# A change to a kernel

A Trainium2 kernel in Tile for eight cores. Each change is traced through the code before it is run; then its result is given, and at the end why.

## The inputs

From the reference program:

~~~python
kernel_name = 'mk_adaln_d1_jaxref_r8_efa4a6'
~~~

The reference program's inputs, by name, type and shape, before any split over the cores:

~~~text
L0_attn_x: bfloat16 [2, 1024, 256]
L0_attn_g_norm: bfloat16 [256]
L0_attn_Wq: bfloat16 [256, 2048]
L0_attn_Wkv: bfloat16 [256, 256]
L0_attn_Wout: bfloat16 [2048, 256]
L0_attn_g_out: bfloat16 [256]
L0_ffn_router_w: bfloat16 [8, 256]
L0_ffn_w1: bfloat16 [8, 352, 256]
L0_ffn_w2: bfloat16 [8, 256, 176]
L0_c: bfloat16 [2, 256]
L0_wmod: bfloat16 [256, 1536]
~~~

## The kernel

This version passes the check below.

~~~python
import concourse.tile as tile
import concourse.bass as bass
from concourse import mybir
from concourse.masks import make_identity
BF = mybir.dt.bfloat16
F16 = mybir.dt.float16
F32 = mybir.dt.float32
U32 = mybir.dt.uint32
AF = mybir.ActivationFunctionType
OP = mybir.AluOpType
AX = mybir.AxisListType
ET = mybir.EngineType
_ALL = ("core_a", "core_b", "hbm")
GROUPS = [list(range(8))]
def input_shard_spec():
    return {
        "L0_attn_x": (None, _ALL, None),
        "L0_ffn_w1": (_ALL, None, None),
        "L0_ffn_w2": (_ALL, None, None),
    }
def kernel(tc, ins, outs):
    nc = tc.nc
    from contextlib import ExitStack
    with ExitStack() as ctx:
        sb = ctx.enter_context(tc.sbuf_pool(name="sb", bufs=1))
        wk = ctx.enter_context(tc.sbuf_pool(name="wk", bufs=2))
        dram = ctx.enter_context(tc.tile_pool(name="dram", bufs=1, space=bass.MemoryType.DRAM))
        psS = ctx.enter_context(tc.psum_pool(name="psS", bufs=3))
        psO = ctx.enter_context(tc.psum_pool(name="psO", bufs=2))
        psM = ctx.enter_context(tc.psum_pool(name="psM", bufs=3))
        modd = dram.tile([4, 2, 256], F32, name="modd")
        every = [sb.tile([128, 8, 258], F16, name=f"every{b}") for b in range(2)]
        W1 = sb.tile([128, 4, 1408], BF, name="W1")
        W2d = dram.tile([8, 2, 88, 256], BF, name="W2d")
        fall = [sb.tile([128, 8, 258], BF, name="fall0")]
        fhalf = [sb.tile([64, 8, 256], BF, name=f"fhalf{i}") for i in range(2)]
        fslow = [sb.tile([128, 8, 256], BF, name=f"fslow{b}") for b in range(2)]
        cc = ctx.enter_context(tc.collective(
            replica_groups=GROUPS, sems=9,
            shared_outs=[every[0][:], every[1][:], W1[:], W2d[:], fall[0][:], *(t[:] for t in fhalf), fslow[0][:], fslow[1][:]]))
        _body(tc, nc, ins, outs[0], sb, wk, psS, psO, psM, every, W1, W2d, modd, fall, fhalf, fslow, cc)
def _body(tc, nc, ins, out, sb, wk, psS, psO, psM, every, W1, W2d, modd, fall, fhalf, fslow, cc):
    from contextlib import ExitStack
    order = ExitStack()
    order.enter_context(tc.manual_schedule(engines={ET.PE, ET.Activation, ET.DVE, ET.Pool, ET.SP}))
    x_d, wmod_d, c_d = ins["L0_attn_x"], ins["L0_wmod"], ins["L0_c"]
    V, S, G, PE = nc.vector, nc.scalar, nc.gpsimd, nc.tensor
    def pm(shape, dt=F32, name="pm"):
        return psM.tile(shape, dt, tag="pm", name=name)
    def pS(shape, dt=F32, name="s"):
        return psS.tile(shape, dt, tag="s", name=name)
    def pO(shape, dt=F32, name="o"):
        return psO.tile(shape, dt, tag="o", name=name)
    x = sb.tile([128, 2, 256], BF, name="x")
    cT = sb.tile([128, 2, 2], BF, name="cT")
    nc.sync.dma_start(out=x[:, 0, :], in_=x_d[0])
    nc.sync.dma_start(out=cT[:], in_=c_d.rearrange("b (k p) -> p b k", p=128))
    wm0 = sb.tile([128, 2, 512], BF, name="wm0")
    wmr = wmod_d.rearrange("(k p) n -> p k n", p=128)
    nc.sync.dma_start(out=wm0[:, :, 256:512], in_=wmr[:, :, 256:512])
    nc.sync.dma_start(out=wm0[:, :, 0:256], in_=wmr[:, :, 0:256])
    nc.sync.dma_start(out=x[:, 1, :], in_=x_d[1])
    gn = sb.tile([128, 2], BF, name="gn")
    nc.sync.dma_start(out=gn[:], in_=ins["L0_attn_g_norm"].rearrange("(k p) -> p k", p=128))
    wkv = sb.tile([128, 2, 256], BF, name="wkv")
    nc.sync.dma_start(out=wkv[:], in_=ins["L0_attn_Wkv"].rearrange("(k p) n -> p k n", p=128))
    wq = sb.tile([128, 2, 2048], BF, name="wq")
    wqr = ins["L0_attn_Wq"].rearrange("(k p) n -> p k n", p=128)
    for cols in (slice(0, 512), slice(512, 1024), slice(1024, 2048)):
        nc.sync.dma_start(out=wq[:, :, cols], in_=wqr[:, :, cols])
    w1o = sb.tile([88, 4, 256], BF, name="w1o")
    nc.sync.dma_start(out=w1o[:], in_=ins["L0_ffn_w1"][0].rearrange("(t p) c -> p t c", p=88))
    w2o = sb.tile([128, 2, 176], BF, name="w2o")
    nc.sync.dma_start(out=w2o[:], in_=ins["L0_ffn_w2"][0].rearrange("(t p) c -> p t c", p=128))
    rw8 = sb.tile([8, 256], BF, name="rw8")
    nc.sync.dma_start(out=rw8[:], in_=ins["L0_ffn_router_w"][:, :])
    go = sb.tile([128, 2], BF, name="go")
    nc.sync.dma_start(out=go[:], in_=ins["L0_attn_g_out"].rearrange("(k p) -> p k", p=128))
    dz = sb.tile([128, 512], BF, name="dz")
    V.memset(dz[:], 0.0)
    mhalf = sb.tile([128, 4], F32, name="mhalf")
    V.memset(mhalf[:], -0.5)
    send = [sb.tile([128, 258], F16, name=f"send{b}") for b in range(2)]
    for b in range(2):
        V.memset(send[b][:, 256:258], 1.0)
    cen = sb.tile([128, 2, 256], F16, name="cen")
    V.memset(cen[:], -1.0 / 256)
    warm = sb.tile([128, 1], F32, name="warm")
    S.activation(out=warm[:], in_=dz[:, 0:1], func=AF.Tanh)
    idb = sb.tile([128, 128], BF, name="idb")
    make_identity(nc, idb[:])
    idh = sb.tile([128, 128], F16, name="idh")
    V.tensor_copy(idh[:], idb[:])
    iota8 = sb.tile([128, 8], F32, name="iota8")
    G.iota(iota8[:], [[1, 8]], base=0, channel_multiplier=0, allow_small_or_imprecise_dtypes=True)
    ones = sb.tile([128, 1], BF, name="ones")
    V.memset(ones[:], 1.0)
    dps = pS([128, 512], name="dummy")
    def dummies(n, w=512):
        for _ in range(n):
            PE.matmul(dps[:, 0:w], dz[:, 0:128], dz[:, 0:w], start=True, stop=True)
    dummies(6)
    def stats(src, name):
        st = sb.tile([128, 6], F32, name="st_" + name)
        V.bn_stats(st[:], src)
        mv = sb.tile([128, 2], F32, name="mv_" + name)
        V.bn_aggr(mv[:], st[:])
        return mv
    def rsq(out_ap, src, eps):
        n = src.shape[-1]
        e = wk.tile([128, n], F32, name="rsq_e", bufs=6)
        V.tensor_scalar(e[:], src, eps, None, OP.add)
        G.tensor_tensor(out_ap, e[:], mhalf[:, 0:n], OP.pow)
    r1 = [sb.tile([128, 1], F32, name=f"r1_{b}") for b in range(2)]
    def x_stats(b):
        st = sb.tile([128, 6], F32, name=f"st_h1_{b}")
        V.bn_stats(st[:], x[:, b, :])
        return st
    def x_aggr(b, st):
        mv = sb.tile([128, 2], F32, name=f"mv_h1_{b}")
        V.bn_aggr(mv[:], st[:])
        rsq(r1[b][:], mv[:, 1:2], 1e-5)
        return mv
    th = sb.tile([128, 2, 2], F32, name="th")
    S.activation(out=th[:], in_=cT[:], func=AF.Tanh, scale=0.5)
    chc = sb.tile([128, 2, 2], F32, name="chc")
    G.tensor_scalar(chc[:], cT[:], 0.5, None, OP.mult)
    mv0 = x_aggr(0, x_stats(0))
    sc = sb.tile([128, 2, 2], F16, name="sc")
    V.scalar_tensor_tensor(sc[:], th[:], 1.0, chc[:], OP.add, OP.mult)
    for k in range(2):
        V.tensor_scalar(cen[:, k, k * 128:(k + 1) * 128], idb[:], -1.0 / 256, None, OP.add)
    mc = sb.tile([128, 2, 2, 2], F32, name="mc")
    for v in range(2):
        colp = pO([128, 2, 2], name="colp")
        for k in range(2):
            for kc in range(2):
                c0 = (256, 0)[v] + 128 * k
                PE.matmul(colp[:, k, :], wm0[:, kc, c0:c0 + 128], sc[:, :, kc], start=(k == 0 and kc == 0),
                          stop=(k == 1 and kc == 1), skip_group_check=True)
        mc_in = colp
        if v == 0:
            dummies(6, 128)
            V.tensor_scalar(mc[:, 0], mc_in[:], 1.0, None, OP.add)
        else:
            sa_in = mc_in
    xnT = [[sb.tile([128, 128], F16, name=f"xnT{b}{k}") for k in range(2)] for b in range(2)]
    hT0 = [[sb.tile([128, 128], F16, name=f"hT0{b}{k}") for k in range(2)] for b in range(2)]
    zf = [sb.tile([128, 256], F16, name=f"zf{b}") for b in range(2)]
    epsk = [sb.tile([128, 1], F32, name=f"epsk{b}") for b in range(2)]
    epsq = [sb.tile([128, 1], F32, name=f"epsq{b}") for b in range(2)]
    r2 = [sb.tile([128, 1], F32, name=f"r2_{b}") for b in range(2)]
    gnf = sb.tile([128, 2], F32, name="gnf")
    def z_op(b, mv):
        V.tensor_scalar(zf[b][:], x[:, b, :], mv[:, 0:1], r1[b][:], OP.subtract, OP.mult)
    def zT_mm(b, alloc):
        tp = [alloc([128, 128], F16, name="zT_ps") for _ in range(2)]
        for k in range(2):
            PE.transpose(tp[k][:], zf[b][:, k * 128:(k + 1) * 128], idh[:])
        return tp
    def hT_evac(b, tp):
        S.activation(out=hT0[b][0][:], in_=tp[0][:], func=AF.Identity, scale=mc[:, 0, 0, b:b + 1],
                     bias=mc[:, 1, 0, b:b + 1])
        V.tensor_scalar(hT0[b][1][:], tp[1][:], mc[:, 0, 1, b:b + 1], mc[:, 1, 1, b:b + 1], OP.mult, OP.add)
    def cen_mm(b):
        dp = [pm([128, 128], name="cen_ps") for _ in range(2)]
        for ko in range(2):
            for kc in range(2):
                PE.matmul(dp[ko][:], cen[:, kc, ko * 128:(ko + 1) * 128], hT0[b][kc][:],
                          start=(kc == 0), stop=(kc == 1))
        return dp
    def xnT_evac(b, dp):
        S.activation(out=xnT[b][0][:], in_=dp[0][:], func=AF.Copy, scale=gnf[:, 0:1])
        V.tensor_scalar(xnT[b][1][:], dp[1][:], gnf[:, 1:2], None, OP.mult)
    sv = [sb.tile([128, 2, 128], BF, name=f"sv{b}") for b in range(2)]
    def sv_op(b, dp):
        for k in range(2):
            S.activation(out=sv[b][:, k, :], in_=dp[k][:], func=AF.Square)
    def var_mm(b, alloc):
        vp = alloc([128, 1], name="var_ps")
        for k in range(2):
            PE.matmul(vp[:], sv[b][:, k, :], ones[:], start=(k == 0), stop=(k == 1))
        return vp
    def h_stats(b, vp):
        e = sb.tile([128, 1], F32, name=f"e_h2_{b}")
        V.tensor_scalar(e[:], vp[:], 1.0 / 256, 1e-5, OP.mult, OP.add)
        G.tensor_tensor(r2[b][:], e[:], mhalf[:, 0:1], OP.pow)
        V.tensor_scalar(epsk[b][:], e[:], 6.25e-14, None, OP.mult)
        V.tensor_scalar(epsq[b][:], e[:], 2.0 ** -12 * 1e-12, None, OP.mult)
    KV = [None, None]
    RK = [sb.tile([128, 1], F32, name=f"rk{b}") for b in range(2)]
    ssk = [sb.tile([128, 1], F32, name=f"ssk{b}") for b in range(2)]
    kn = [sb.tile([128, 128], F16, name=f"kn{b}") for b in range(2)]
    def kv_mm(b):
        KV[b] = pm([128, 256], name="kv_ps")
        for k in range(2):
            PE.matmul(KV[b][:], xnT[b][k][:], wkv[:, k, :], start=(k == 0), stop=(k == 1))
        sqk = sb.tile([128, 128], F32, name=f"sqk{b}")
        S.activation(out=sqk[:], in_=KV[b][:, 0:128], func=AF.Square, scale=0.25, accum_out=ssk[b][:])
    def v_op(b):
        V.tensor_scalar(send[b][:, 128:256], KV[b][:, 128:256], r2[b][:], None, OP.mult)
    ok = sb.tile([128, 48], F32, name="ok")
    def k_check(b):
        V.scalar_tensor_tensor(send[b][:, 257:258], ssk[b][:], RK[b][:], RK[b][:], OP.mult, OP.mult)
    def q_check(b, j, ss, r):
        c = ok[:, 16 * b + 4 * j:16 * b + 4 * j + 4]
        G.tensor_tensor(c, ss, r, OP.mult)
        G.tensor_tensor(c, c, r, OP.mult)
    def kn_op(b):
        V.tensor_scalar(kn[b][:], KV[b][:, 0:128], RK[b][:], None, OP.mult)
    def kT_op(b):
        kt = pm([128, 128], F16, name="kT_ps")
        PE.transpose(kt[:], kn[b][:], idh[:])
        V.tensor_copy(send[b][:, 0:128], kt[:])
    def head_send(b):
        cc.remote_dma_broadcast_einops(every[b][:], send[b][:], remote_sem=cc.sems[b], repeat="R p f -> S p R f")
        cc.wait_inc(cc.sems[b], 16, acquire=[every[b][:]])
    qT = [[sb.tile([128, 4, 128], F16, name=f"qT{b}{j}") for j in range(4)] for b in range(2)]
    def q_mm(b, j, alloc):
        qp = alloc([128, 4, 128], name="q_ps")
        for k in range(2):
            PE.matmul(qp[:], xnT[b][k][:], wq[:, k, j * 512:(j + 1) * 512], start=(k == 0), stop=(k == 1))
        return qp
    def q_rest(b, j, qp):
        sq = wk.tile([128, 4, 128], F32, name="sq")
        S.activation(out=sq[:], in_=qp[:], func=AF.Square, scale=0.25)
        yield
        yield
        ss = wk.tile([128, 4], F32, name="ss", bufs=4)
        V.tensor_reduce(ss[:], sq[:], axis=AX.X, op=OP.add)
        yield
        r = wk.tile([128, 4], F32, name="rq", bufs=4)
        rsq(r[:], ss[:], epsq[b][:])
        yield
        yield
        yield
        yield
        qn = wk.tile([128, 4, 128], F16, name="qn", bufs=3)
        V.tensor_tensor(qn[:], qp[:], r[:].unsqueeze(2).to_broadcast([128, 4, 128]), OP.mult)
        yield
        yield
        tp = pm([128, 4, 128], F16, name="qT_ps")
        for h in range(4):
            PE.transpose(tp[:, h, :], qn[:, h, :], idh[:])
        yield
        V.tensor_copy(qT[b][j][:], tp[:])
        q_check(b, j, ss[:], r[:])
        yield
    def q_chunk(b, j):
        qp = q_mm(b, j, pm)
        yield
        yield from q_rest(b, j, qp)
    def run(g, n=99):
        for _ in range(n):
            if next(g, 0) == 0:
                return
    z_op(0, mv0)
    tp0 = zT_mm(0, pm)
    dummies(4, 128)
    V.tensor_copy(mc[:, 1], sa_in[:])
    V.tensor_copy(gnf[:], gn[:])
    hT_evac(0, tp0)
    st1 = x_stats(1)
    dummies(1, 256)
    dp0 = cen_mm(0)
    xnT_evac(0, dp0)
    mv1 = x_aggr(1, st1)
    sv_op(0, dp0)
    kv_mm(0)
    vp0 = var_mm(0, pS)
    q0 = q_mm(0, 0, pO)
    h_stats(0, vp0)
    ss = sb.tile([128, 4], F32, name="ss0")
    sq = sb.tile([128, 4, 128], F32, name="sq0")
    rq = sb.tile([128, 4], F32, name="rq0")
    qn = sb.tile([128, 4, 128], F16, name="qn0")
    for h in range(4):
        S.activation(out=sq[:, h, :], in_=q0[:, h, :], func=AF.Square, scale=0.25, accum_out=ss[:, h:h + 1])
    rsq(RK[0][:], ssk[0][:], epsk[0][:])
    z_op(1, mv1)
    v_op(0)
    rsq(rq[:, 0:2], ss[:, 0:2], epsq[0][:])
    kn_op(0)
    k_check(0)
    tp1 = zT_mm(1, pS)
    rsq(rq[:, 2:4], ss[:, 2:4], epsq[0][:])
    kT_op(0)
    head_send(0)
    q1 = q_mm(0, 1, pO)
    wm1 = sb.tile([128, 2, 1024], BF, name="wm1")
    V.memset(wm1[0:1, 0, 0:1], 0.0)
    nc.sync.dma_start(out=wm1[:], in_=wmr[:, :, 512:1536])
    w1t = sb.tile([128, 2, 352], BF, name="w1t")
    w2t = sb.tile([88, 2, 256], BF, name="w2t")
    W2 = sb.tile([128, 11, 256], BF, name="W2")
    rwT = sb.tile([128, 2, 8], BF, name="rwT")
    p1 = pm([128, 2, 352], BF, name="w1_ps")
    for k in range(2):
        for t in range(4):
            PE.transpose(p1[:, k, t * 88:(t + 1) * 88], w1o[:, t, k * 128:(k + 1) * 128], idb[0:88, 0:88])
    def q0_norm(i):
        V.tensor_tensor(qn[:, 2 * i:2 * i + 2, :], q0[:, 2 * i:2 * i + 2, :],
                        rq[:, 2 * i:2 * i + 2].unsqueeze(2).to_broadcast([128, 2, 128]), OP.mult)
        qt0 = pm([128, 2, 128], F16, name="qT_ps")
        for h in range(2):
            PE.transpose(qt0[:, h, :], qn[:, 2 * i + h, :], idh[:])
        return qt0
    q1r = q_rest(0, 1, q1)
    run(q1r, 1)
    qt0 = q0_norm(0)
    hT_evac(1, tp1)
    V.tensor_copy(qT[0][0][:, 0:2, :], qt0[:])
    S.activation(out=w1t[:], in_=p1[:], func=AF.Copy)
    dp1 = cen_mm(1)
    xnT_evac(1, dp1)
    sv_op(1, dp1)
    qt0 = q0_norm(1)
    q_check(0, 0, ss[:], rq[:])
    V.tensor_copy(qT[0][0][:, 2:4, :], qt0[:])
    p2 = pm([88, 2, 256], BF, name="w2_ps")
    for t in range(2):
        for hh_ in range(2):
            PE.transpose(p2[:, t, hh_ * 128:(hh_ + 1) * 128], w2o[:, hh_, t * 88:(t + 1) * 88], idb[:])
    vp1 = var_mm(1, pS)
    kv_mm(1)
    S.activation(out=w2t[:], in_=p2[:], func=AF.Copy)
    h_stats(1, vp1)
    rt = pm([128, 2, 8], BF, name="rw_ps")
    for k in range(2):
        PE.transpose(rt[:, k, :], rw8[:, k * 128:(k + 1) * 128], idb[0:8, 0:8])
    S.activation(out=rwT[:], in_=rt[:], func=AF.Copy)
    run(q1r, 4)
    def head_b():
        rsq(RK[1][:], ssk[1][:], epsk[1][:])
        yield
        yield
        v_op(1)
        k_check(1)
        yield
        kn_op(1)
        yield
        yield
        yield
        kt = pm([128, 128], F16, name="kT_ps")
        PE.transpose(kt[:], kn[1][:], idh[:])
        yield
        yield
        V.tensor_copy(send[1][:, 0:128], kt[:])
        head_send(1)
        V.tensor_copy(wo[0:1, 0, 0:1], send[1][0:1, 0:1])
        nc.sync.dma_start(out=wo[:], in_=ins["L0_attn_Wout"].rearrange("(k p) n -> p k n", p=128))
        yield
    wo = sb.tile([128, 16, 256], BF, name="wo")
    W2g = sb.tile([128, 11, 256], F16, name="W2g")
    def w2_scale():
        for m in range(11):
            G.tensor_tensor(W2g[:, m, :], W2[:, m, :], GB[:, 1, :], OP.mult)
            yield
    MR = sb.tile([128, 4, 2, 256], F32, name="MR")
    G1, GB, SB, CB = (MR[:, v, :, :] for v in range(4))
    def mod_late():
        col = pm([128, 4, 2, 2], name="col")
        mms = [(v, k, kc) for v in range(4) for k in range(2) for kc in range(2)]
        for v, k, kc in mms:
            c0 = (0, 768, 256, 512)[v] + 128 * k
            PE.matmul(col[:, v, :, k], wm1[:, kc, c0:c0 + 128], sc[:, :, kc],
                      start=((v, k, kc) == mms[0]), stop=((v, k, kc) == mms[-1]), skip_group_check=True)
            if k == 1 and kc == 1 and v in (0, 1, 2):
                yield
        yield
        yield
        f = sb.tile([128, 4, 2, 2], F32, name="fs_f")
        u = sb.tile([128, 2, 2, 2], F32, name="fs_u")
        V.tensor_scalar(u[:], col[:, 0:2], -0.25, 0.25, OP.max, OP.min)
        s = sb.tile([128, 2, 2, 2], F32, name="fs_s")
        V.tensor_scalar(s[:], col[:, 0:2], 0.0, 0.5, OP.is_ge, OP.mult)
        V.tensor_tensor(u[:], col[:, 0:2], u[:], OP.subtract)
        V.tensor_copy(f[:, 2, :, :], col[:, 2, :, :])
        V.tensor_scalar(f[:, 3, :, :], col[:, 3, :, :], 1.0, None, OP.add)
        yield
        V.scalar_tensor_tensor(f[:, 0:2], s[:], -0.25, u[:], OP.add, OP.add)
        yield
        V.tensor_tensor(f[:, 0, :, :], f[:, 0, :, :], go[:].unsqueeze(1).to_broadcast([128, 2, 2]), OP.mult)
        yield
        hi = sb.tile([128, 16], F16, name="fs_hi")
        V.tensor_copy(hi[:], f[:].rearrange("p v b k -> p (v b k)"))
        yield
        lo = sb.tile([128, 16], F16, name="fs_lo")
        V.tensor_tensor(lo[:], f[:].rearrange("p v b k -> p (v b k)"), hi[:], OP.subtract)
        yield
        yield
        m = pm([16, 128], name="m1")
        PE.matmul(m[:], hi[:], idh[:], start=True, stop=False)
        PE.matmul(m[:], lo[:], idh[:], start=False, stop=True)
        yield
        rows = sb.tile([16, 128], F32, name="rows")
        V.tensor_copy(rows[:], m[:])
        nc.sync.dma_start(out=modd[:].rearrange("v b (k c) -> (v b k) c", k=2), in_=rows[:])
        nc.sync.dma_start(out=MR[:], in_=modd[:].unsqueeze(0).to_broadcast([128, 4, 2, 256]))
        yield
    def expert_send():
        cc.remote_dma_broadcast_einops(
            W1[:].rearrange("p a (r i) -> p a r i", r=8), w1t[:].rearrange("p k (a i) -> p (k a) i", a=2),
            remote_sem=cc.sems[2], repeat="R p a i -> S p a R i")
        yield
        cc.remote_dma_broadcast_einops(
            W2d[:], w2t[:], remote_sem=cc.sems[3], repeat="R p t h -> S R t p h")
        cc.wait_inc(cc.sems[2], 16, acquire=[W1[:]])
        yield
    def w2_load():
        cc.wait_inc(cc.sems[3], 16, acquire=[W2d[:]])
        nc.sync.dma_start(out=W2[:], in_=W2d[:].rearrange("r t p h -> (r t p) h").rearrange("(q m) h -> q m h", m=11))
        yield
    OT = [sb.tile([128, 16, 128], F16, name=f"OT{b}") for b in range(2)]
    Y = [None, None]
    def outproj(b, heads):
        for h in heads:
            PE.matmul(Y[b][:], OT[b][:, h, :], wo[:, h, :], start=(h == 0), stop=(h == 15))
    def group_norm(g, o, on):
        i = 2 * (g % 2)
        rl = wk.tile([128, 2, 1], F32, name="rl")
        V.reciprocal(rl[:], o[:, :, 128:129])
        V.tensor_tensor(on[:, i:i + 2, :], o[:, :, 0:128], rl[:].to_broadcast([128, 2, 128]), OP.mult)
    def group_post(b, g, o, on):
        yield
        group_norm(g, o, on)
        yield
        if g % 2 == 0 and not (b == 1 and g == 6):
            return
        hs_ = range(4) if g != 7 or b == 0 else range(2, 4)
        if b == 1 and g == 6:
            hs_ = range(2)
        yield
        if not (b == 1 and g >= 6):
            yield
        tp = pm([128, len(hs_), 128], F16, name="oT_ps")
        for a, h in enumerate(hs_):
            PE.transpose(tp[:, a, :], on[:, h, :], idh[:])
        yield
        h0 = 4 * (g // 2) + hs_[0]
        V.tensor_copy(OT[b][:, h0:h0 + len(hs_), :], tp[:])
        yield
    X1 = sb.tile([128, 2, 256], F32, name="X1")
    hT = [sb.tile([128, 2, 128], F16, name=f"hT{b}") for b in range(2)]
    wr = [sb.tile([128, 128], BF, name=f"wr{b}") for b in range(2)]
    W1v = W1[:].rearrange("p a (q m) -> p a m q", m=11)
    def post_ln(b):
        y = Y[b]
        mv = stats(y[:], f"o1_{b}")
        r = sb.tile([128, 1], F32, name=f"ro1_{b}")
        rsq(r[:], mv[:, 1:2], 1e-5)
        t = wk.tile([128, 256], F32, name="t_o")
        V.scalar_tensor_tensor(t[:], y[:], mv[:, 0:1], G1[:, b, :], OP.subtract, OP.mult)
        yield
        yield
        V.scalar_tensor_tensor(X1[:, b, :], t[:], r[:], x[:, b, :], OP.mult, OP.add)
        mv2 = stats(X1[:, b, :], f"o2_{b}")
        rr = sb.tile([128, 1], F32, name=f"ro2_{b}")
        rsq(rr[:], mv2[:, 1:2], 1e-5)
        t2 = wk.tile([128, 256], F32, name="t_o2")
        V.scalar_tensor_tensor(t2[:], X1[:, b, :], mv2[:, 0:1], CB[:, b, :], OP.subtract, OP.mult)
        yield
        yield
        h = wk.tile([128, 256], F16, name="h_o")
        V.scalar_tensor_tensor(h[:], t2[:], rr[:], SB[:, b, :], OP.mult, OP.add)
        yield
        yield
        yield
        tp = [pm([128, 128], F16, name=f"hT_ps{k}") for k in range(2)]
        for k in range(2):
            PE.transpose(tp[k][:], h[:, k * 128:(k + 1) * 128], idh[:])
        S.activation(out=hT[b][:, 0, :], in_=tp[0][:], func=AF.Copy)
        V.tensor_copy(hT[b][:, 1, :], tp[1][:])
        yield
        yield
    def router(b, scale=0.25):
        lp = pm([128, 8], name="lg_ps")
        for k in range(2):
            PE.matmul(lp[:], hT[b][:, k, :], rwT[:, k, :], start=(k == 0), stop=(k == 1))
        yield
        m8 = wk.tile([128, 8], F32, name="m8")
        i8 = wk.tile([128, 8], U32, name="i8")
        V.max_with_indices(m8[:], i8[:], lp[:])
        d = wk.tile([128, 1], F32, name="dlt")
        V.tensor_tensor(d[:], m8[:, 0:1], m8[:, 1:2], OP.subtract)
        e = wk.tile([128, 2, 8], F32, name="e12")
        V.tensor_tensor(e[:], iota8[:].unsqueeze(1).to_broadcast([128, 2, 8]),
                        i8[:, 0:2].unsqueeze(2).to_broadcast([128, 2, 8]), OP.is_equal)
        tt = wk.tile([128, 1], F32, name="tt")
        S.activation(out=tt[:], in_=d[:], func=AF.Tanh, scale=0.5)
        yield
        ed = wk.tile([128, 8], F32, name="ed")
        V.tensor_tensor(ed[:], e[:, 0, :], e[:, 1, :], OP.subtract)
        es = wk.tile([128, 8], F32, name="es")
        V.tensor_tensor(es[:], e[:, 0, :], e[:, 1, :], OP.add)
        yield
        wx = wk.tile([128, 8, 16], F16, name="wx")
        V.scalar_tensor_tensor(wx[:], ed[:].unsqueeze(2).to_broadcast([128, 8, 16]), tt[:],
                               es[:].unsqueeze(2).to_broadcast([128, 8, 16]), OP.mult, OP.add)
        yield
        yield
        wp = pm([128, 128], F16, name="wT_ps")
        PE.transpose(wp[:], wx[:].rearrange("p e i -> p (e i)"), idh[:])
        yield
        V.tensor_scalar(wr[b][:], wp[:], scale, None, OP.mult)
        ready.append(b)
        yield
    ready = []
    act = [sb.tile([128, 11, 128], BF, name=f"act{b}") for b in range(2)]
    def moe_a_mm(j0, c):
        gu = pm([128, 2, 2, 128], name="gu_ps")
        for a in range(2):
            for i in range(c):
                for k in range(2):
                    PE.matmul(gu[:, a, i, :], W1v[:, 2 * k + a, j0 + i], hT[0][:, k, :],
                              start=(k == 0 and i == 0 and a == 0), stop=(k == 1 and i == c - 1 and a == 1),
                              skip_group_check=True)
        return gu
    def moe_a_evac(c, gu):
        t = wk.tile([128, 2, 128], F32, name="ta", bufs=3)
        S.activation(out=t[:, 0:c, :], in_=gu[:, 0, 0:c, :], func=AF.Tanh, scale=0.5)
        ub = wk.tile([128, 2, 128], BF, name="uba", bufs=6)
        S.activation(out=ub[:, 0:c, :], in_=gu[:, 1, 0:c, :], func=AF.Copy)
        return t, ub
    def moe_a_gate(c, gu):
        s1 = wk.tile([128, 2, 128], BF, name="sa_", bufs=6)
        S.activation(out=s1[:, 0:c, :], in_=gu[:, 0, 0:c, :], func=AF.Silu)
        return s1
    def moe_a_up(c, gu):
        ub = wk.tile([128, 2, 128], BF, name="uba", bufs=6)
        S.activation(out=ub[:, 0:c, :], in_=gu[:, 1, 0:c, :], func=AF.Copy, scale=2.0)
        return ub
    def moe_a_silu(c, gu):
        return moe_a_gate(c, gu), moe_a_up(c, gu)
    def moe_a_s(c, gu, t):
        s1 = wk.tile([128, 2, 128], BF, name="sa_", bufs=6)
        V.scalar_tensor_tensor(s1[:, 0:c, :], t[:, 0:c, :], 1.0, gu[:, 0, 0:c, :], OP.add, OP.mult)
        return s1
    def w_bc(b, n):
        return wr[b][:].unsqueeze(1).to_broadcast([128, n, 128])
    def moe_a_act(j0, c, s1, ub):
        u1 = wk.tile([128, 2, 128], BF, name="ua_", bufs=3)
        G.tensor_tensor(u1[:, 0:c, :], ub[:, 0:c, :], w_bc(0, c), OP.mult)
        G.tensor_tensor(act[0][:, j0:j0 + c, :], s1[:, 0:c, :], u1[:, 0:c, :], OP.mult)
    half = []
    def moe_a_pairs(js):
        for j0 in js:
            gu = moe_a_mm(j0, 2)
            yield
            t, ub = moe_a_evac(2, gu)
            yield
            half.append((j0, 2, moe_a_s(2, gu, t), ub))
            yield
    def moe_a_products():
        for _ in range(3):
            while not (half and ready):
                yield
            moe_a_act(*half.pop(0))
            yield
    CH = [(0, 4), (4, 4), (8, 3)]
    def moe_half(b, a, m0, n, dst):
        for i in range(n):
            for k in range(2):
                PE.matmul(dst[:, i, :], W1v[:, 2 * k + a, m0 + i], hT[b][:, k, :],
                          start=(k == 0 and i == 0), stop=(k == 1 and i == n - 1), skip_group_check=True)
    def moe_silu(m0, n, alloc):
        gp = alloc([128, 4, 128], name="g_ps")
        moe_half(1, 0, m0, n, gp)
        s1 = wk.tile([128, 4, 128], BF, name="s1", bufs=3)
        S.activation(out=s1[:, 0:n, :], in_=gp[:, 0:n, :], func=AF.Silu)
        return s1
    def moe_g(b, m0, n, alloc):
        gp = alloc([128, 4, 128], name="g_ps")
        moe_half(b, 0, m0, n, gp)
        t = wk.tile([128, 4, 128], F32, name="mt", bufs=3)
        S.activation(out=t[:, 0:n, :], in_=gp[:, 0:n, :], func=AF.Tanh, scale=0.5)
        return gp, t
    def moe_u(b, m0, n, alloc):
        up = alloc([128, 4, 128], name="u_ps")
        moe_half(b, 1, m0, n, up)
        ub = wk.tile([128, 4, 128], BF, name="ub", bufs=3)
        S.activation(out=ub[:, 0:n, :], in_=up[:, 0:n, :], func=AF.Copy)
        return ub
    def moe_s(m0, n, gp, t):
        s1 = wk.tile([128, 4, 128], BF, name="s1", bufs=3)
        V.scalar_tensor_tensor(s1[:, 0:n, :], t[:, 0:n, :], 1.0, gp[:, 0:n, :], OP.add, OP.mult)
        return s1
    def moe_m(m0, n, s1, ub):
        m1 = wk.tile([128, 4, 128], BF, name="m1_", bufs=3)
        V.tensor_tensor(m1[:, 0:n, :], s1[:, 0:n, :], ub[:, 0:n, :], OP.mult)
        return m1
    def down_mm(b, y2, m0, n):
        w = W2g if b else W2
        for m in range(m0, m0 + n):
            PE.matmul(y2[:], act[b][:, m, :], w[:, m, :], start=(m == 0), stop=(m == 10))
    fins = [sb.tile([128, 258], BF, name="fin0")]
    def guard():
        for b in range(2):
            V.tensor_copy(ok[:, 32 + 8 * b:40 + 8 * b], every[b][:, :, 257])
            yield
        V.tensor_scalar(ok[:], ok[:], 4.0, None, OP.is_le)
        yield
        V.memset(fins[0][:, 257:258], 0.0)
        V.tensor_reduce(fins[0][:, 256:257], ok[:], axis=AX.X, op=OP.min)
        yield
    def fin_send(b, fin, dst, sem):
        cc.remote_dma_broadcast_einops(dst[:], fin[:], remote_sem=sem, repeat="R p f -> S p R f")
        cc.wait_inc(sem, 16, acquire=[dst[:]])
        nc.sync.dma_start(out=out[b].rearrange("(r p) c -> p r c", p=128), in_=dst[:, :, 0:256])
    def fin_op(b, y2):
        fh = sb.tile([128, 256], BF, name="finh")
        for i in range(2):
            rows = slice(64 * i, 64 * i + 64)
            V.tensor_tensor(fh[rows, :], y2[rows, :], X1[rows, b, :], OP.add)
            sem = cc.sems[5 if i == 0 else 8]
            cc.remote_dma_broadcast_einops(fhalf[i][:], fh[rows, :], remote_sem=sem, repeat="R p f -> S p R f")
            cc.wait_inc(sem, 16, acquire=[fhalf[i][:]])
        for i in range(2):
            nc.sync.dma_start(out=out[b].rearrange("(r i p) c -> i p r c", i=2, p=64)[i], in_=fhalf[i][:])
    steps = [(b, g, j) for b in range(2) for g in range(8) for j in range(4)]
    N = len(steps)
    P = [None] * N
    def qk(i):
        b, g, j = steps[i]
        s = pS([128, 2, 2, 128], name="s")
        for u in range(2):
            PE.matmul(s[:, u, :, :], every[b][:, 2 * j + u, 0:128], qT[b][g // 2][:, 2 * (g % 2):2 * (g % 2) + 2, :],
                      start=(u == 0), stop=(u == 1), skip_group_check=True)
        p = wk.tile([128, 2, 2, 128], BF, name="p", bufs=4)
        S.activation(out=p[:], in_=s[:], func=AF.Exp)
        P[i] = p
    def chain(*gs):
        for g in gs:
            yield from g
    def post_a():
        Y[0] = pm([128, 256], name="y_ps0")
        outproj(0, range(12))
        yield
        outproj(0, range(12, 16))
        yield
        yield from post_ln(0)
        active.append(router(0))
        active.append(chain(moe_a_pairs((0, 2, 4))))
        active.append(moe_a_products())
    starts = {
        0: [q1r, q_chunk(0, 2), head_b()],
        6: [q_chunk(0, 3)],
        13: [mod_late()],
        4: [expert_send()],
        18: [w2_load()],
        14: [q_chunk(1, 0)],
        20: [q_chunk(1, 1)],
        25: [q_chunk(1, 2)],
        30: [q_chunk(1, 3)],
        36: [post_a()],
        39: [w2_scale()],
        48: [guard()],
    }
    active = []
    qk(0)
    qk(1)
    o = None
    for i in range(N):
        b, g, j = steps[i]
        if i + 2 < N:
            qk(i + 2)
        if j == 0:
            o = pO([128, 2, 129], name="o")
        for u in range(2):
            for h in range(2):
                PE.matmul(o[:, h, :], P[i][:, u, h, :], every[b][:, 2 * j + u, 128:257],
                          start=(j == 0 and u == 0 and h == 0), stop=(j == 3 and u == 1 and h == 1),
                          skip_group_check=True)
        if j == 3:
            if g % 2 == 0:
                on = wk.tile([128, 4, 128], F16, name="on")
            active.insert(0, group_post(b, g, o, on))
        active += starts.get(i, [])
        for f in list(active):
            if next(f, 0) == 0:
                active.remove(f)
    dps2 = pS([128, 512], name="dummy2")
    def dummies2(n, w=512):
        for _ in range(n):
            PE.matmul(dps2[:, 0:w], dz[:, 0:128], dz[:, 0:w], start=True, stop=True)
    last, *others = active
    run(last, 2)
    Y[1] = pS([128, 256], name="y_ps1")
    outproj(1, range(10))
    run(last, 1)
    outproj(1, range(10, 14))
    run(last)
    outproj(1, range(14, 16))
    S.activation(out=warm[:], in_=dz[:, 0:1], func=AF.Silu)
    ln = post_ln(1)
    for f in others:
        run(f)
    gu5 = moe_a_mm(10, 1)
    gu3 = moe_a_mm(6, 2)
    gu4 = moe_a_mm(8, 2)
    s5, ub5 = moe_a_silu(1, gu5)
    ub3 = moe_a_up(2, gu3)
    ub4 = moe_a_up(2, gu4)
    s3 = moe_a_gate(2, gu3)
    s4 = moe_a_gate(2, gu4)
    run(ln, 1)
    ua5 = wk.tile([128, 128], BF, name="ua5")
    V.tensor_tensor(ua5[:], ub5[:, 0, :], wr[0][:], OP.mult)
    ua3 = wk.tile([128, 2, 128], BF, name="ua3")
    G.tensor_tensor(ua3[:], ub3[:], w_bc(0, 2), OP.mult)
    ua4 = wk.tile([128, 2, 128], BF, name="ua4")
    G.tensor_tensor(ua4[:], ub4[:], w_bc(0, 2), OP.mult)
    y2a = pO([128, 256], name="y2_ps")
    down_mm(0, y2a, 0, 6)
    dummies2(2)
    run(ln, 2)
    V.tensor_tensor(act[0][:, 10, :], s5[:, 0, :], ua5[:], OP.mult)
    V.tensor_tensor(act[0][:, 6:8, :], s3[:], ua3[:], OP.mult)
    dummies2(4)
    run(ln, 1)
    V.tensor_tensor(act[0][:, 8:10, :], s4[:], ua4[:], OP.mult)
    run(ln, 3)
    down_mm(0, y2a, 6, 5)
    run(ln)
    t_f = wk.tile([128, 256], F32, name="t_f")
    V.tensor_tensor(t_f[:], y2a[:], GB[:, 0, :], OP.mult)
    G.tensor_tensor(fins[0][:, 0:256], t_f[:], X1[:, 0, :], OP.add)
    fin_send(0, fins[0], fall[0], cc.sems[4])
    rt = router(1, 0.5)
    run(rt, 1)
    (a0, n0), (a1, n1), (a2, n2) = CH
    run(rt, 1)
    s0 = moe_silu(a0, n0, pS)
    run(rt, 3)
    u0 = moe_u(1, a0, n0, pS)
    s1_ = moe_silu(a1, n1, pS)
    run(rt)
    def act_op(m0, n, m):
        V.tensor_tensor(act[1][:, m0:m0 + n, :], m[:, 0:n, :], w_bc(1, n), OP.mult)
    u1 = moe_u(1, a1, n1, pO)
    act_op(a0, n0, moe_m(a0, n0, s0, u0))
    s2_ = moe_silu(a2, n2, pO)
    act_op(a1, n1, moe_m(a1, n1, s1_, u1))
    u2 = moe_u(1, a2, n2, pS)
    act_op(a2, n2, moe_m(a2, n2, s2_, u2))
    bad = sb.tile([128, 1], BF, name="bad")
    okr = sb.tile([128, 1], F32, name="okr")
    V.tensor_reduce(okr[:], fall[0][:, :, 256], axis=AX.X, op=OP.min)
    V.tensor_scalar(bad[:], okr[:], 1.0, None, OP.is_lt)
    y2 = pS([128, 256], name="y2_ps")
    down_mm(1, y2, 0, 11)
    nbad = pm([1, 1], name="nbad")
    PE.matmul(nbad[:], bad[:], ones[:], start=True, stop=True)
    fin_op(1, y2)
    nbi = sb.tile([1, 1], mybir.dt.int32, name="nbi")
    V.tensor_copy(nbi[:], nbad[:])
    order.close()
    rv = nc.values_load(nbi[0:1, 0:1], min_val=0, max_val=128)
    def slow_attention(b):
        for h in range(16):
            sp = [pS([128, 4, 128], name="s") for _ in range(2)]
            m2 = wk.tile([128, 2], F32, name="sl_m2")
            for u in range(2):
                PE.matmul(sp[u][:], qT[b][h // 4][:, h % 4, :], every[b][:, 4 * u:4 * u + 4, 0:128], start=True, stop=True)
                V.tensor_reduce(m2[:, u:u + 1], sp[u][:], axis=AX.XY, op=OP.max)
            nm = wk.tile([128, 1], F32, name="sl_nm")
            V.tensor_tensor(nm[:], m2[:, 0:1], m2[:, 1:2], OP.max)
            V.tensor_scalar(nm[:], nm[:], -1.0, None, OP.mult)
            p = wk.tile([128, 8, 128], F16, name="sl_p")
            l2 = wk.tile([128, 2], F32, name="sl_l2")
            for u in range(2):
                S.activation(out=p[:, 4 * u:4 * u + 4, :], in_=sp[u][:], func=AF.Exp, bias=nm[:], accum_out=l2[:, u:u + 1])
            rl = wk.tile([128, 1], F32, name="sl_rl")
            V.tensor_tensor(rl[:], l2[:, 0:1], l2[:, 1:2], OP.add)
            V.reciprocal(rl[:], rl[:])
            tp = pm([128, 8, 128], F16, name="sl_pT")
            for k in range(8):
                PE.transpose(tp[:, k, :], p[:, k, :], idh[:])
            pT = wk.tile([128, 8, 128], F16, name="sl_pTs")
            V.tensor_copy(pT[:], tp[:])
            o = pO([128, 128], name="sl_o")
            for k in range(8):
                PE.matmul(o[:], pT[:, k, :], every[b][:, k, 128:256], start=(k == 0), stop=(k == 7))
            on = wk.tile([128, 128], F16, name="sl_on")
            V.tensor_scalar(on[:], o[:], rl[:], None, OP.mult)
            tp2 = pm([128, 128], F16, name="sl_oT")
            PE.transpose(tp2[:], on[:], idh[:])
            V.tensor_copy(OT[b][:, h, :], tp2[:])
    with tc.If(rv > 0):
        for b in range(2):
            slow_attention(b)
            Y[b] = pm([128, 256], name="sl_y")
            outproj(b, range(16))
            run(post_ln(b))
            run(router(b))
            for m0, n in CH:
                g = moe_g(b, m0, n, pS)
                u = moe_u(b, m0, n, pS)
                ms = moe_m(m0, n, moe_s(m0, n, *g), u)
                V.tensor_tensor(act[b][:, m0:m0 + n, :], ms[:, 0:n, :], w_bc(b, n), OP.mult)
            y2 = pO([128, 256], name="sl_y2")
            for m in range(11):
                PE.matmul(y2[:], act[b][:, m, :], W2[:, m, :], start=(m == 0), stop=(m == 10))
            t = wk.tile([128, 256], F32, name="t_f")
            V.tensor_tensor(t[:], y2[:], GB[:, b, :], OP.mult)
            fin = sb.tile([128, 256], BF, name=f"sl_fin{b}")
            V.tensor_tensor(fin[:], t[:], X1[:, b, :], OP.add)
            fin_send(b, fin, fslow[b], cc.sems[6 + b])
~~~

## The check

Each version is built for the chip and then run in the instruction-level simulator with its race detector on. The run must end, and the outputs must be finite and agree with the reference within bounds. A version can fail by a data race, a semaphore race, a deadlock, NaN or inf, wrong values, a read of memory that it has not written, or a refusal by the build. The simulator fills memory that was never written with NaN and refuses most reads of bytes that still belong to an earlier tile. Tile gives a tile its slot at its first write; tiles of one tag take their slots in the order in which the code first writes them, while other ready work may be reordered; a deadlock over slots is found when the kernel is built.

## Change 1, to the kernel above

~~~diff
--- before.py
+++ after.py
@@ -119,13 +119,15 @@
     def x_aggr(b, st):
         mv = sb.tile([128, 2], F32, name=f"mv_h1_{b}")
         V.bn_aggr(mv[:], st[:])
+        return mv
+    def r1_op(b, mv):
         rsq(r1[b][:], mv[:, 1:2], 1e-5)
-        return mv
     th = sb.tile([128, 2, 2], F32, name="th")
     S.activation(out=th[:], in_=cT[:], func=AF.Tanh, scale=0.5)
     chc = sb.tile([128, 2, 2], F32, name="chc")
     G.tensor_scalar(chc[:], cT[:], 0.5, None, OP.mult)
     mv0 = x_aggr(0, x_stats(0))
+    r1_op(0, mv0)
     sc = sb.tile([128, 2, 2], F16, name="sc")
     V.scalar_tensor_tensor(sc[:], th[:], 1.0, chc[:], OP.add, OP.mult)
     for k in range(2):
@@ -181,12 +183,13 @@
         for k in range(2):
             PE.matmul(vp[:], sv[b][:, k, :], ones[:], start=(k == 0), stop=(k == 1))
         return vp
+    eh = [sb.tile([128, 1], F32, name=f"eh{b}") for b in range(2)]
     def h_stats(b, vp):
-        e = sb.tile([128, 1], F32, name=f"e_h2_{b}")
-        V.tensor_scalar(e[:], vp[:], 1.0 / 256, 1e-5, OP.mult, OP.add)
-        G.tensor_tensor(r2[b][:], e[:], mhalf[:, 0:1], OP.pow)
-        V.tensor_scalar(epsk[b][:], e[:], 6.25e-14, None, OP.mult)
-        V.tensor_scalar(epsq[b][:], e[:], 2.0 ** -12 * 1e-12, None, OP.mult)
+        V.tensor_scalar(epsk[b][:], vp[:], 6.25e-14 / 256, 6.25e-19, OP.mult, OP.add)
+        V.tensor_scalar(epsq[b][:], vp[:], 2.0 ** -20 * 1e-12, 2.0 ** -12 * 1e-17, OP.mult, OP.add)
+        V.tensor_scalar(eh[b][:], vp[:], 1.0 / 256, 1e-5, OP.mult, OP.add)
+    def r2_op(b):
+        G.tensor_tensor(r2[b][:], eh[b][:], mhalf[:, 0:1], OP.pow)
     KV = [None, None]
     RK = [sb.tile([128, 1], F32, name=f"rk{b}") for b in range(2)]
     ssk = [sb.tile([128, 1], F32, name=f"ssk{b}") for b in range(2)]
@@ -263,8 +266,9 @@
     st1 = x_stats(1)
     dummies(1, 256)
     dp0 = cen_mm(0)
+    mv1 = x_aggr(1, st1)
     xnT_evac(0, dp0)
-    mv1 = x_aggr(1, st1)
+    r1_op(1, mv1)
     sv_op(0, dp0)
     kv_mm(0)
     vp0 = var_mm(0, pS)
@@ -277,15 +281,17 @@
     for h in range(4):
         S.activation(out=sq[:, h, :], in_=q0[:, h, :], func=AF.Square, scale=0.25, accum_out=ss[:, h:h + 1])
     rsq(RK[0][:], ssk[0][:], epsk[0][:])
+    r2_op(0)
     z_op(1, mv1)
-    v_op(0)
+    S.activation(out=send[0][:, 128:256], in_=KV[0][:, 128:256], func=AF.Copy, scale=r2[0][:])
+    tp1 = zT_mm(1, pS)
     rsq(rq[:, 0:2], ss[:, 0:2], epsq[0][:])
     kn_op(0)
     k_check(0)
-    tp1 = zT_mm(1, pS)
     rsq(rq[:, 2:4], ss[:, 2:4], epsq[0][:])
     kT_op(0)
     head_send(0)
+    hT_evac(1, tp1)
     q1 = q_mm(0, 1, pO)
     wm1 = sb.tile([128, 2, 1024], BF, name="wm1")
     V.memset(wm1[0:1, 0, 0:1], 0.0)
@@ -295,7 +301,7 @@
     W2 = sb.tile([128, 11, 256], BF, name="W2")
     rwT = sb.tile([128, 2, 8], BF, name="rwT")
     p1 = pm([128, 2, 352], BF, name="w1_ps")
-    for k in range(2):
+    def w1_T(k):
         for t in range(4):
             PE.transpose(p1[:, k, t * 88:(t + 1) * 88], w1o[:, t, k * 128:(k + 1) * 128], idb[0:88, 0:88])
     def q0_norm(i):
@@ -307,32 +313,35 @@
         return qt0
     q1r = q_rest(0, 1, q1)
     run(q1r, 1)
+    w1_T(0)
+    dp1 = cen_mm(1)
+    w1_T(1)
     qt0 = q0_norm(0)
-    hT_evac(1, tp1)
-    V.tensor_copy(qT[0][0][:, 0:2, :], qt0[:])
-    S.activation(out=w1t[:], in_=p1[:], func=AF.Copy)
-    dp1 = cen_mm(1)
     xnT_evac(1, dp1)
     sv_op(1, dp1)
+    V.tensor_copy(qT[0][0][:, 0:2, :], qt0[:])
     qt0 = q0_norm(1)
     q_check(0, 0, ss[:], rq[:])
     V.tensor_copy(qT[0][0][:, 2:4, :], qt0[:])
+    S.activation(out=w1t[:], in_=p1[:], func=AF.Copy)
     p2 = pm([88, 2, 256], BF, name="w2_ps")
     for t in range(2):
         for hh_ in range(2):
             PE.transpose(p2[:, t, hh_ * 128:(hh_ + 1) * 128], w2o[:, hh_, t * 88:(t + 1) * 88], idb[:])
     vp1 = var_mm(1, pS)
     kv_mm(1)
-    S.activation(out=w2t[:], in_=p2[:], func=AF.Copy)
     h_stats(1, vp1)
-    rt = pm([128, 2, 8], BF, name="rw_ps")
-    for k in range(2):
-        PE.transpose(rt[:, k, :], rw8[:, k * 128:(k + 1) * 128], idb[0:8, 0:8])
-    S.activation(out=rwT[:], in_=rt[:], func=AF.Copy)
+    run(q1r, 2)
+    V.tensor_copy(w2t[:], p2[:])
     run(q1r, 4)
     def head_b():
         rsq(RK[1][:], ssk[1][:], epsk[1][:])
-        yield
+        r2_op(1)
+        yield
+        rt = pm([128, 2, 8], BF, name="rw_ps")
+        for k in range(2):
+            PE.transpose(rt[:, k, :], rw8[:, k * 128:(k + 1) * 128], idb[0:8, 0:8])
+        V.tensor_copy(rwT[:], rt[:])
         yield
         v_op(1)
         k_check(1)
~~~

### Trace

1. The diff, hunk by hunk.
 - `x_aggr` loses its `rsq`, which moves to the new `r1_op` (`r1[b]`); both batches call it.
 - `h_stats` computes `epsk`, `epsq` and the new `eh[b]` straight from `vp`; the new `r2_op` writes `r2[b]` on Pool.
 - `mv1 = x_aggr(1, st1)` moves ahead of `xnT_evac(0, dp0)`.
 - `v_op(0)` becomes a ScalarE Copy from `KV[0]` with `scale=r2[0][:]`; `tp1` (psS) and `hT_evac(1, tp1)` move earlier.
 - The `p1` transposes become `w1_T(k)`, placed around `cen_mm(1)`; `dp1`, both `q0_norm` calls and the `w1t` copy are reordered (tag `pm`, 3 slots).
 - The `w2t` copy goes to VectorE; `run(q1r, 2)` is added; the `rt`/`rwT` work moves into `head_b`.

2. Constants in `h_stats`. Previously e = vp/256 + 1e-5, with `epsk` = 6.25e-14·e and `epsq` = 2^-12·1e-12·e. Now `epsk` = vp·6.25e-14/256 + 6.25e-19, and 6.25e-14·1e-5 = 6.25e-19. `epsq` = vp·2^-20·1e-12 + 2^-12·1e-17, which also matches. The smallest term, about 2.4e-21, is a normal fp32 number. The values agree up to rounding.

3. Are the new names written before they are read? `r1[0]` is set by `r1_op(0, mv0)` before `z_op(0, mv0)`. `r1[1]` is set by `r1_op(1, mv1)` before `z_op(1, mv1)`. `eh[0]` comes from `h_stats(0, vp0)`, then `r2_op(0)`, then the ScalarE Copy. For batch 1, `h_stats(1, vp1)` precedes `head_b`, whose first part calls `r2_op(1)`, and `v_op(1)` comes two yields later. `rt` is assigned inside `head_b`, so it is local and does not clash with the later `rt = router(1, 0.5)`. `rwT` is written at loop trip 1 and read only by a router started after trip 36. No read precedes its writer.

4. Operand legality. The new `S.activation(... func=AF.Copy, scale=r2[0][:])` reads fp32 PSUM and writes F16 SBUF; `xnT_evac` already uses a Copy with a `[128,1]` scale. `V.tensor_copy(w2t[:], p2[:])` and `V.tensor_copy(rwT[:], rt[:])` read bf16 PSUM, and the Trainium skill on PSUM allows VectorE reads of any dtype. Pool touches only `eh`, `mhalf` and `r2`, all in SBUF. All are legal.

5. Can ScalarE's Copy and VectorE's `kn_op(0)` collide on the `KV[0]` bank? Both read it and no data edge joins them. The skill on PSUM says that two reading engines collide too. Tile serializes two engines' accesses to one bank within a tensor, and these are two reads of one tile. The same pair shape stands in `xnT_evac` on VectorE and `sv_op` on ScalarE, both reading `dp[1]`. The bank tracking orders them.

6. `pm` slots in the prologue, in first-write order: `tp0` (1, 2), `dp0` (3, 4), `KV[0]` (5), `kt` (6), `p1` (7), `dp1` (8, 9), `qt0` (10), `qt0` (11), `p2` (12), `KV[1]` (13).
 - 7 needs `dp0` gone: `xnT_evac(0)` and `sv_op(0)` are earlier.
 - 8 and 9 need `KV[0]` and `kt` gone. Their last readers, the ScalarE Copy, `kn_op(0)` and the copy in `kT_op(0)`, all precede `cen_mm(1)` and wait on nothing after it.
 - 10 finds `p1`, `dp1[0]` and `dp1[1]` live. PE waits there. VectorE runs the `qn` product, then its half of `xnT_evac(1)`; ScalarE runs its half and `sv_op(1)`. None needs `qt0`, so `dp1` is released.
 - 11 follows VectorE's second `qn` product, and the slots of `dp1` suffice.
 - 12 and 13: VectorE copies both `qt0` tiles, and ScalarE copies `p1` into `w1t` after `w1_T(1)`. `p2` waits for VectorE's copy after `h_stats(1, vp1)`; `var_mm` is ahead of `kv_mm(1)` on PE, so no loop closes.

7. psS: `dps`, `vp0`, `tp1` twice, `vp1`. With three slots the second `tp1` takes the slot of `dps`, whose last use is `dummies(1, 256)`, or of `vp0`, read by `h_stats(0, vp0)` earlier. `vp1` follows those releases. psO: `q0` and `q1` follow the two `colp` tiles, both already read. This closes.

8. Generator counts. `q1r` has now taken 1 + 2 + 4 = 7 yields: `sq` at the first, `ss` at the third, `r` at the fourth. Trip 0 issues `qn`, trip 1 nothing, trip 2 the `pm` transposes, trip 3 the copy into `qT[0][1]`. `qk` first uses that at step 8, issued in trip 6. `q1` in psO is released at trip 0, ahead of the second `o` at trip 4.

9. `pm` in the first trips. Trip 0: `KV[1]` is live and `q_chunk(0, 2)` takes a second slot until its `qn` at trip 8. Trip 1: `rt` takes the third, free since `p2` was copied, and VectorE copies it at once. Trip 2: `q1r` wants a slot while `KV[1]` is still live, since `kn_op(1)` runs at trip 3 and on VectorE follows `q1r`'s copy. Does that deadlock? It would if slots were handed out in strict rotation. They come from a free pool, and `rt`'s slot is free by then. The passing kernel confirms this: at trip 6 its `q_chunk(0, 3)` in rotation would need the slot that `q_chunk(0, 2)` holds until trip 8, behind a `group_norm` that needs PE work of trip 7. Trip 6: `q_chunk(0, 2)`, `kt` and `q_chunk(0, 3)` make three. This closes with no spare slot.

10. Cross-engine order around `head_send(0)`. Pool runs the `RK[0]` pow, the `r2[0]` pow, then the two `rq` pows, each fed by earlier VectorE work. ScalarE's Copy waits for `r2[0]`, then `hT_evac(1)` waits for `tp1`, which needs only `z_op(1)`. `send[0]` columns 0:128, 128:256 and 257 are all written before the send, and 256 was memset. The `w1t` and `w2t` copies still precede `expert_send` at trip 4. Semaphores and their counts are untouched.

11. `p1` is written in two halves with `cen_mm(1)` between. It sits in its own bank (1408 of 2048 bytes), each transpose stands alone with even counts, and no accumulation group shares the bank.

12. The riskiest place is the `pm` slot for `q1r` at trip 2; the `rwT` copy of trip 1, ahead of it on VectorE, releases it. The shared `KV[0]` read is closed by bank tracking. No fault was found, so the forecast is that the version passes.

Verdict before the run: it passes the check (chance of passing: 86 in 100).

### Result

The version passed the check.

## Why change 1 passed

A near version deadlocked:

~~~text
concourse.bass_interp.DeadlockException: Deadlock detected!
Tile q_ps_522 (needed by I-523, InstMatmult from kernel.py::225) is waiting for a slot of tag 'pm' of pool 'psM' (bufs=3); all of that tag's slots are held by kT_ps_520, qT_ps_515, q_ps_429.
If the tiles on a line above must be live at the same time, raise bufs= for their tag or give some of them another tag.
Core 0, ins I-524, InstMatmult from kernel.py::225 deadlocked waiting for instruction I-523, InstMatmult from kernel.py::225 to start in instruction I-524
Core 0, ins I-526, InstMatmult from kernel.py::635 deadlocked waiting for instruction I-524, InstMatmult from kernel.py::225 to start in instruction I-526
[cut]
~~~

From that version to this one:

~~~diff
--- before.py
+++ after.py
@@ -332,6 +332,7 @@
     kv_mm(1)
     h_stats(1, vp1)
+    run(q1r, 2)
     V.tensor_copy(w2t[:], p2[:])
-    run(q1r, 2)
+    run(q1r, 4)
     def head_b():
         rsq(RK[1][:], ssk[1][:], epsk[1][:])
~~~

The easiest place to break is tag `pm`, three slots, at trips 2 and 6. After `run(q1r, 2)` and `run(q1r, 4)`, `q1r` has taken 7 yields. Its transposes therefore come at trip 2, in the slot that the `rwT` copy of trip 1 released, and `V.tensor_copy(qT[b][j][:], tp[:])` comes at trip 3. At trip 6 `q_chunk(0, 2)` and `kt` hold two slots, and the third is free for `q_chunk(0, 3)`.

The near version lacks `run(q1r, 4)`, so `q1r` had taken only 3 yields. Its transposes fall at trip 6 and its copy at trip 7. At trip 6 `q_ps_522`, likely `q_chunk(0, 3)`, finds the three holders named: `q_ps_429` (last read at trip 8), `kT_ps_520` (copied at trip 8) and `qT_ps_515`.

The likely closing edge is that `qk(9)`, issued at the top of trip 7, reads `qT[0][1]`, so the later copy into it must wait. `qk(9)` sits behind I-523 on the tensor queue; I-526 is likely its first matmul. The other two releases queue on VectorE behind that copy. The slot rule and holders come from the message; the trips come from the code. The passing copy at trip 3 also precedes `qk(8)`, the first reader, at trip 6.

On a chip. No chip run of this version is shown, and a pass in the simulator leaves that open.

The trace in hindsight. Steps 8 and 9 decided it: 7 yields put the transposes at trip 2 and the copy at trip 3, and at trip 6 `q_chunk(0, 2)`, `kt` and `q_chunk(0, 3)` fill the three slots. The near run settles that a fourth request there deadlocks when `q1r`'s tile still holds a slot and its copy comes after `qk(9)` in code order.

One side remark is false. Step 10: "`tp1`, which needs only `z_op(1)`" — the transposes also read `idh[:]` and need psS slots; step 7 had closed the slots.

The pass settles step 9's doubt about rotation: in rotation `q1r`'s tile would take `KV[1]`'s slot, held until `kn_op(1)` at trip 3, which VectorE runs after `q1r`'s copy into `qT[0][1]`. It also settles for the checker the shared `KV[0]` read of step 5. No step rested on left-out lines.

To carry over. When a change alters how far a generator is advanced before a manually scheduled loop, recount by trip which tiles of its tag are live at each new request, and whether its final copy still comes before the first reader in code order.
